# A change to a kernel

A Trainium2 kernel in raw Bass. Each change is traced through the code before it is run; then its result is given, and at the end why.

## The inputs

From the reference program:

~~~python
kernel_name = 'mk_adj_resnorm_d2_adj_r2_7b6e1e'
~~~

The reference program's inputs, by name, type and shape:

~~~text
x: float32 [2048, 512]
adj: float32 [2048, 2048]
L0_gnn_adj_scaling_factor: float32 []
L0_gnn_weight: float32 [512, 512]
L0_gnn_wgt_alpha: float32 []
L0_gnn_act_alpha: float32 []
L0_gnn_act_alpha2: float32 []
~~~

## The kernel

This version passes the check below. Parts that the changes do not touch are left out, as marked.

~~~python
from contextlib import ExitStack
import concourse.bass as bass
from concourse import mybir
F32 = mybir.dt.float32
F32R = mybir.dt.float32r
F16 = mybir.dt.float16
U8 = mybir.dt.uint8
I32 = mybir.dt.int32
ALU = mybir.AluOpType
ACT = mybir.ActivationFunctionType
AX = mybir.AxisListType
RMAX = bass.bass_isa.ReduceOp.max
RADD = bass.bass_isa.ReduceOp.add
P = 128
MAGIC = 1.5 * 2.0 ** 23
EXPONENT = 0x7F800000
TOP = 2.0 ** 14
ZS = 2.0 ** 11
US = 2.0 ** 5
EPS = 1e-5
BITS_A = 15.0
BITS_W = 7.0
SF, ALPHA_W, ALPHA_A, ALPHA_A2 = range(4)
def build(nc, x, adj, sf, weight, wgt_alpha, act_alpha, act_alpha2, out):
    N, F = x.shape
    NB = N // P
    FC = F // P
    J = 4
    NS = NB // J
    G = NB // 4
    H = NB // 2
    NZP = NB - J
    AT0 = 4
    LEAD = 3
    LN0 = 2
    RS0 = 1
    ST0 = 16
    WN = F * F
# ... lines 39 to 42 left out
    w_v = weight.rearrange("(c p) n -> p c n", p=P)
    out_blk = out.rearrange("(b p) f -> b p f", p=P)
    x1_d = nc.dram_tensor("x1_scratch", (NB, P, F), F32, kind="Internal").ap()
    u_d = nc.dram_tensor("u_scratch", (H, P, 2, F), F16, kind="Internal").ap()
    with ExitStack() as ctx:
        def sb(name, shape, dt):
            return ctx.enter_context(nc.sbuf_tensor(name, shape, dt))
        def sem(name):
            return ctx.enter_context(nc.semaphore(name))
# ... lines 52 to 54 left out
        q_sb = q_u[:, :, :, :].rearrange("p k t f -> p (k t) f")
        nat = sb("nat", [P, J, N], F32)
# ... lines 57 to 60 left out
        x1t = sb("x1t", [P, 2, F], F32)
        u_st = x1t[:, 0, :].bitcast(F16).rearrange("p (t f) -> p t f", t=2)
        dump = sb("dump", [P, N], U8)
        ident = sb("ident", [P, P], F32)
        par = sb("par", [P, 4], F32)
        parb = sb("parb", [P, 4], F32)
        pinv = sb("pinv", [P, 4], F32)
        c1 = sb("c1", [P, 1], F32)
        k2 = sb("k2", [P, 1], F32)
        wst = sb("wst", [P, 8], F32)
        rmax = sb("rmax", [P, J], F32)
        rmx = sb("rmx", [P, 3], F32)
# ... lines 73 to 76 left out
        c2 = sb("c2", [P, NS], F32)
        c4 = sb("c4", [P, NS], F32)
        rowsum = sb("rowsum", [P, NB], F32)
# ... lines 80 to 91 left out
        with nc.sbuf_tensor("wi", [P, FC, F], F32R) as wi, nc.sbuf_tensor("xit", [P, 2, 2, F], F32R) as xit:
# ... lines 93 to 95 left out
        xz = bb[:, :, :, :, :].rearrange("p a t k c -> p (a t k c)").bitcast(F32).rearrange(
            "p (s f) -> p s f", s=4)
        xr = at_hi[:, :, N // 2:N].bitcast(F32)
        t1 = at_lo[:, 2:4, N // 2:N].bitcast(F32)
        wr = at_lo[:, 6:6 + FC, N // 2:N].bitcast(F32)
        ps = ctx.enter_context(nc.psum_tensor("ps", [P, 8, 512], F32))
        OUT, XT, TB = 0, 2, 4
# ... lines 103 to 107 left out
        ld_w = sem("ld_w")
        ld_x = [sem(f"ld_x{g}") for g in range(G)]
        ld_nat = [sem(f"ld_nat{j}") for j in range(J)]
        ld_xe = [sem(f"ld_xe{i}") for i in range(2)]
        ld_xz = [sem(f"ld_xz{i}") for i in range(4)]
# ... lines 113 to 115 left out
        st_u = sem("st_u")
        par_all = sem("par_all")
        par_step = sem("par_step")
        w_step = sem("w_step")
        w_sum = sem("w_sum")
        w_tot = sem("w_tot")
        wi_done = sem("wi_done")
        x_clip = sem("x_clip")
        x_int = sem("x_int")
        xt_done = sem("xt_done")
        xh_done = sem("xh_done")
        xl_done = sem("xl_done")
        clip_done = sem("clip_done")
        q_done = sem("q_done")
        out_ready = sem("out_ready")
        out_free = sem("out_free")
        rmax_done = sem("rmax_done")
# ... lines 133 to 136 left out
        sc_done = sem("sc_done")
# ... lines 138 to 140 left out
        rs_done = sem("rs_done")
# ... lines 142 to 151 left out
        zp_done = sem("zp_done")
# ... lines 153 to 161 left out
        def bank(n):
            return ps[:, n % 2, :] if isinstance(n, int) else ps[:, bass.ds(n % 2, 1), :].rearrange("p a f -> p (a f)")
        N2, N3, N4 = NB, 2 * NB, 3 * NB
        block = ctx.enter_context(nc.Block())
        @block.sync
        def _(sp):
            sp.wait_ge(par_zero, 1)
            for i, a in enumerate((sf, wgt_alpha, act_alpha, act_alpha2)):
                sp.dma_start(par[0:1, i:i + 1], a.rearrange("(a b) -> a b", a=1)).then_inc(ld_par, 16)
            sp.dma_start(wr, w_v).then_inc(ld_w, 16)
            for g in range(G):
                sp.dma_start(xr[:, 4 * g:4 * g + 4, :], x_grp[g]).then_inc(ld_x[g], 16)
            for j in range(J):
                sp.dma_start(nat[:, j, :], adj_rows[j]).then_inc(ld_nat[j], 16)
            for i in range(2):
                sp.dma_start(xe[:, i, :], x_blk[i]).then_inc(ld_xe[i], 16)
            def store_x1(m, i):
                sp.wait_ge(ln_out, LN0 + m + 1)
                sp.dma_start(x1_d[m], x1t[:, i, :]).then_inc(st_x1[i], 16)
            def load_x(m, i):
                sp.wait_ge(out_free, N2 + m - 1)
                sp.dma_start(xe[:, i, :], x_blk[m]).then_inc(ld_xe[i], 16)
            with sp.Fori(0, NS - 1) as S:
                sp.wait_ge(at_done, AT0 + S * NB + NB)
                for j in range(J):
                    sp.wait_ge(rs_done, RS0 + S * J + j + 1)
                    sp.dma_start(nat[:, j, :], adj_rows[S * J + J + j]).then_inc(ld_nat[j], 16)
                for j in range(J):
                    load_x(S * J + j + 2, j % 2)
                    store_x1(S * J + j, j % 2)
            for h in range(2):
                sp.dma_start(sa[:, h, :, :], adj_half[h, :, :, 0:P]).then_inc(ld_sa[h], 16)
            for i in range(2):
                sp.wait_ge(st_x1[i], ST0 + 16 * (NZP // 2))
            for k in range(4):
                sp.dma_start(xz[:, k, :], x1_d[k]).then_inc(ld_xz[k], 16)
            for j in range(J):
                if j < 2:
                    load_x(NZP + j + 2, j % 2)
                store_x1(NZP + j, j % 2)
                if j < 2:
                    for i in range(4):
                        k = 4 * (j + 1) + i
                        sp.wait_ge(zp_done, k - 3)
                        sp.dma_start(xz[:, i, :], x1_d[k]).then_inc(ld_xz[i], 16)
            def load_half(i, h):
                sp.wait_ge(b_done, 2 * i + h - 1)
                sp.dma_start(sa[:, h, :, :], adj_half[h, :, :, bass.ts(i, P)]).then_inc(ld_sa[h], 16)
            with sp.Fori(1, H) as i:
                load_half(i, 0)
                load_half(i, 1)
            load_half(H, 0)
            load_half(H, 1)
            def store_u(i):
                sp.wait_ge(out_free, N3 + i + 1)
                sp.dma_start(u_d[i - H], u_st).then_inc(st_u, 16)
            with sp.Fori(H + 1, NB) as i:
                load_half(i, 0)
                load_half(i, 1)
                store_u(i - 1)
            for i in range(2):
                sp.wait_ge(st_x1[i], ST0 + 16 * (NB // 2))
                sp.dma_start(xe[:, i, :], x1_d[i]).then_inc(ld_xe[i], 16)
            sp.wait_ge(out_ready, N4)
            sp.wait_ge(st_u, ST0 + 16 * (H - 1))
            for k in range(H - 1):
                sp.dma_start(z[:, H + k, :, :], u_d[k]).then_inc(ld_u[k], 16)
            store_u(NB - 1)
            sp.wait_ge(st_u, ST0 + 16 * H)
            sp.dma_start(z[:, NB - 1, :, :], u_d[H - 1]).then_inc(ld_u[H - 1], 16)
            def final(m, b, i, more):
                sp.wait_ge(ln_out, LN0 + m + 1)
                sp.dma_start(out_blk[b], x1t[:, i, :]).then_inc(st_x1[i], 16)
                if more:
                    sp.wait_ge(out_free, N4 + b + 1)
                    sp.dma_start(xe[:, i, :], x1_d[b + 2]).then_inc(ld_xe[i], 16)
            with sp.Fori(0, NB // 2 - 1) as g:
                for i in range(2):
# ... lines 240 to 242 left out
            for i in range(2):
                sp.wait_ge(st_x1[i], ST0 + 16 * NB)
        @block.gpsimd
        def _(pool):
            nc.gpsimd.memset(par[:, :], 0.0).then_inc(par_zero, 1)
            nc.gpsimd.memset(ident[:, :], 0.0).then_inc(ident_zero, 1)
            nc.gpsimd.memset(cst[:, 0:1], EPS).then_inc(consts, 1)
            nc.gpsimd.memset(cst[:, 1:2], 0.0).then_inc(consts, 1)
            nc.gpsimd.memset(nhalf[:, :], -0.5).then_inc(consts, 1)
            nc.gpsimd.memset(mv[:, :, :], 0.0).then_inc(ln_out, LN0)
            nc.gpsimd.memset(colsum[:, :, :], 0.0).then_inc(at_done, AT0)
            for i in range(2):
                nc.gpsimd.memset(rv[:, i, :], 0.0).then_inc(st_x1[i], ST0)
            nc.gpsimd.memset(rmx[:, :], 0.0).then_inc(st_u, ST0)
            pool.wait_ge(ident_zero, 1)
            nc.gpsimd.affine_select(out=ident[:, :], in_=ident[:, :], compare_op=ALU.not_equal, fill=1.0,
                                    base=0, pattern=[[-1, P]], channel_multiplier=1).then_inc(ident_done, 1)
            pool.wait_ge(ld_par, 64)
            nc.gpsimd.partition_all_reduce(parb[:, :], par[:, :], P, RADD).then_inc(par_all, 1)
            pool.wait_ge(w_sum, 1)
            nc.gpsimd.partition_all_reduce(wst[:, 1:2], wst[:, 0:1], P, RADD).then_inc(w_tot, 1)
            pool.wait_ge(rs_done, RS0)
            nc.gpsimd.partition_all_reduce(wst[:, 4:5], wst[:, 3:4], P, RADD).then_inc(w_tot, 1)
            pool.wait_ge(w_step, 3)
            pool.wait_ge(consts, 3)
            nc.gpsimd.tensor_tensor(wst[:, 6:7], wst[:, 5:6], nhalf[:, 0:1], ALU.pow).then_inc(w_tot, 1)
            for g in range(G):
                pool.wait_ge(x_clip, g + 1)
                v = xr[:, 4 * g:4 * g + 4, :]
                nc.gpsimd.tensor_scalar(v, v, BITS_A, MAGIC, ALU.mult, ALU.add).then_inc(x_int, 1)
            for b in range(NB):
                pool.wait_ge(clip_done, b + 1)
                nc.gpsimd.tensor_scalar(q_sb[:, b, :], t1[:, b % 2, :], 1.0, -MAGIC, ALU.mult, ALU.add).then_inc(q_done, 1)
            def largest(S):
                pool.wait_ge(rmx_part, S + 1)
                nc.gpsimd.tensor_tensor(rmx[:, 2:3], rmx[:, 0:1], cst[:, 1:2], ALU.add).then_inc(rmx_copy, 1)
                pool.wait_ge(consts, 3)
                pool.wait_ge(rmx_copy, S + 1)
                nc.gpsimd.partition_all_reduce(rmx[:, 1:2], rmx[:, 2:3], P, RMAX).then_inc(rmx_all, 1)
            largest(0)
            def rstd(m, i):
                pool.wait_ge(mv_done, m + 1)
                nc.gpsimd.tensor_tensor(rv[:, i, 0:1], mv[:, i, 1:2], cst[:, 0:1], ALU.add).then_inc(ve_done, 1)
                pool.wait_ge(ve_done, m + 1)
                nc.gpsimd.tensor_tensor(rv[:, i, 1:2], rv[:, i, 0:1], nhalf[:, 0:1], ALU.pow).then_inc(rstd_done, 1)
                pool.wait_ge(consts, 3)
                pool.wait_ge(rstd_done, m + 1)
                nc.gpsimd.tensor_scalar(rv[:, i, 2:3], mv[:, i, 0:1], rv[:, i, 1:2], -1.0,
                                        ALU.mult, ALU.mult).then_inc(nmr_done, 1)
            with pool.Fori(0, NS - 1) as S:
                for j in range(J - 1):
                    rstd(S * J + j, j % 2)
                largest(S + 1)
                rstd(S * J + J - 1, (J - 1) % 2)
            pool.wait_ge(dg_step, NS + 6)
            nc.gpsimd.tensor_tensor(dpow[:, :], degm[:, :], nhalf[:, :], ALU.pow).then_inc(dg_pow, 1)
            for j in range(J):
                rstd(NZP + j, j % 2)
            with pool.Fori(0, NB // 2) as g:
                for i in range(2):
                    rstd(NB + 2 * g + i, i)
        @block.scalar
        def _(act):
            act.wait_ge(w_step, 2)
            nc.scalar.activation(dump[:, :].rearrange("p (c n) -> p c n", c=FC), wr, ACT.Square,
                                 accum_out=wst[:, 3:4]).then_inc(rs_done, RS0)
            def x_hi(b, i):
                act.wait_ge(xt_done, b + 1)
                if not isinstance(b, int) or b >= 2:
                    act.wait_ge(out_ready, b - 1)
                nc.scalar.activation(xit[:, i, 0, :], ps[:, XT + i, :], ACT.Copy, bias=-MAGIC).then_inc(xh_done, 1)
            def relu(b, i):
                act.wait_ge(out_ready, b + 1)
                if not isinstance(b, int) or b >= 2:
                    act.wait_ge(q_done, b - 1)
                else:
                    act.wait_ge(par_step, 4)
                nc.scalar.activation(t1[:, i, :], ps[:, OUT + i, :], ACT.Relu, scale=c1[:, 0:1]).then_inc(out_free, 1)
            x_hi(0, 0)
            x_hi(1, 1)
# ... lines 323 to 328 left out
            relu(NB - 1, 1)
            def at_high(S, k):
                act.wait_ge(tb_ready, S * NB + k + 1)
                nc.scalar.activation(at_hi[:, k, bass.ts(S, J * P)], ps[:, TB + k % 4, :], ACT.Copy,
                                     scale=s_a[:, bass.ds(S, 1)],
                                     accum_out=colsum[:, k, bass.ds(S, 1)]).then_inc(ah_done, 1)
            def sum_rows(S, j):
                act.wait_ge(ld_nat[j], 16 * S + 16)
                act.wait_ge(rs_done, RS0 + S * J + j)
                nc.scalar.activation(dump[:, :], nat[:, j, :], ACT.Copy,
                                     accum_out=rowsum[:, bass.ds(S * J + j, 1)]).then_inc(rs_done, 1)
            def normalise(m, i, used):
                act.wait_ge(nmr_done, m + 1)
                act.wait_ge(st_x1[i], used)
                nc.scalar.activation(x1t[:, i, :], ts[:, i, :], ACT.Identity, scale=rv[:, i, 1:2],
                                     bias=rv[:, i, 2:3]).then_inc(ln_out, 1)
            with act.Fori(0, NS - 1) as S:
                act.wait_ge(sc_done, S + 1)
                for k in range(NB):
                    at_high(S, k)
                sum_rows(S, 0)
                sum_rows(S, 1)
                for j in range(J):
                    normalise(S * J + j, j % 2, ST0 + 32 * S + 16 * (j // 2))
                    if j == 0:
                        sum_rows(S, 2)
                        sum_rows(S, 3)
            act.wait_ge(sc_done, NS)
            for k in range(NB):
                at_high(NS - 1, k)
            for j in range(J):
                sum_rows(NS - 1, j)
            def z_back(k):
                act.wait_ge(ld_xz[k % 4], 16 * (k // 4) + 16)
                nc.scalar.activation(z[:, k, 0, :], xz[:, k % 4, :], ACT.Copy, scale=dz[:, k:k + 1]).then_inc(zph, 1)
            def z_here(j):
                k = NZP + j
                act.wait_ge(ln_out, LN0 + k + 1)
                nc.scalar.activation(z[:, k, 0, :], x1t[:, j % 2, :], ACT.Copy, scale=dz[:, k:k + 1]).then_inc(zdh, 1)
            def last_norm(j):
                if j >= 2:
                    act.wait_ge(zd_done, j - 1)
                normalise(NZP + j, j % 2, ST0 + 16 * ((NZP + j) // 2))
            def b_high(i, h, diagonal):
                if diagonal:
                    act.wait_ge(diag, i + 1)
                else:
                    act.wait_ge(add2, 2 * i + h + 1)
                if not isinstance(i, int) or i > 0:
                    if h == 0:
                        act.wait_ge(half_used, i)
                    else:
                        act.wait_ge(out_ready, N3 + i)
                nc.scalar.activation(bb[:, h, 0, :, :], sa[:, h, :, :], ACT.Copy, scale=bsc[:, 2:3]).then_inc(bh_done, 1)
            def u_high(i, dst):
                act.wait_ge(out_ready, N3 + i + 1)
                nc.scalar.activation(dst, bank(i), ACT.Copy, scale=eu[:, bass.ds(i, 1)]).then_inc(uh_done, 1)
            def u_staged(i):
                act.wait_ge(st_u, 16 * (i - H) + 16)
                u_high(i, u_st[:, 0, :])
            last_norm(0)
            act.wait_ge(dg_done, 1)
            act.wait_ge(at_done, AT0 + NS * NB)
            for k in range(0, 4):
                z_back(k)
            last_norm(1)
            z_here(0)
            for k in range(4, 8):
                z_back(k)
            last_norm(2)
            z_here(1)
            for k in range(8, NZP):
                z_back(k)
            z_here(2)
            act.wait_ge(zp_done, NZP)
            b_high(0, 0, True)
            b_high(0, 1, False)
            last_norm(3)
            z_here(3)
            with act.Fori(1, H) as i:
                b_high(i, 0, True)
# ... lines 410 to 413 left out
            b_high(H, 1, True)
            act.wait_ge(zd_done, J)
            act.wait_ge(st_x1[0], ST0 + 16 * (NB // 2))
            with act.Fori(H + 1, NB) as i:
                b_high(i, 0, False)
                u_staged(i - 1)
                b_high(i, 1, True)
            u_staged(NB - 1)
            act.wait_ge(st_u, 16 * H + ST0)
            with act.Fori(0, NB // 2) as g:
                for i in range(2):
                    normalise(NB + 2 * g + i, i, ST0 + 16 * (NB // 2) + 16 * g)
        @block.vector
        def _(dve):
            def step(s, n, ins):
                ins.then_inc(s, 1)
                dve.wait_ge(s, n)
            dve.wait_ge(ld_w, 16)
            nc.vector.tensor_reduce(wst[:, 0:1], wr, AX.XY, ALU.add).then_inc(w_sum, 1)
            dve.wait_ge(par_all, 1)
            step(par_step, 1, nc.vector.reciprocal(pinv[:, :], parb[:, :]))
            nc.vector.tensor_scalar(c1[:, :], parb[:, ALPHA_A:ALPHA_A + 1], 1.0 / BITS_A,
                                    parb[:, ALPHA_W:ALPHA_W + 1], ALU.mult, ALU.mult).then_inc(par_step, 1)
            nc.vector.tensor_scalar(k2[:, :], parb[:, ALPHA_A2:ALPHA_A2 + 1], 1.0 / BITS_A,
                                    parb[:, SF:SF + 1], ALU.mult, ALU.mult).then_inc(par_step, 1)
            dve.wait_ge(par_step, 3)
            nc.vector.tensor_scalar(c1[:, :], c1[:, :], pinv[:, ALPHA_A2:ALPHA_A2 + 1], BITS_A / BITS_W,
                                    ALU.mult, ALU.mult).then_inc(par_step, 1)
            nc.vector.tensor_scalar(k2[:, :], k2[:, :], pinv[:, SF:SF + 1], None, ALU.mult).then_inc(par_step, 1)
            dve.wait_ge(w_tot, 1)
            step(w_step, 1, nc.vector.tensor_scalar(wst[:, 2:3], wst[:, 1:2], -1.0 / WN, None, ALU.mult))
            step(w_step, 2, nc.vector.tensor_scalar(wr, wr, wst[:, 2:3], None, ALU.add))
            def clip_x(g):
                dve.wait_ge(ld_x[g], 16)
                v = xr[:, 4 * g:4 * g + 4, :]
                nc.vector.tensor_scalar(v, v, pinv[:, ALPHA_A:ALPHA_A + 1], 1.0, ALU.mult, ALU.min).then_inc(x_clip, 1)
            dve.wait_ge(w_tot, 2)
            nc.vector.tensor_scalar(wst[:, 5:6], wst[:, 4:5], 1.0 / (WN - 1), None, ALU.mult).then_inc(w_step, 1)
            clip_x(0)
            dve.wait_ge(w_tot, 3)
            step(w_step, 4, nc.vector.tensor_scalar(wst[:, 7:8], wst[:, 6:7], pinv[:, ALPHA_W:ALPHA_W + 1], None, ALU.mult))
            step(w_step, 5, nc.vector.tensor_scalar(wr, wr, wst[:, 7:8], 1.0, ALU.mult, ALU.min))
            step(w_step, 6, nc.vector.tensor_scalar(wr, wr, -1.0, BITS_W, ALU.max, ALU.mult))
            nc.vector.tensor_scalar(wi[:, :, :], wr, MAGIC, -MAGIC, ALU.add, ALU.add).then_inc(wi_done, 1)
            for g in range(1, G):
                clip_x(g)
            def x_lo(b, i):
                dve.wait_ge(xh_done, b + 1)
                nc.vector.scalar_tensor_tensor(out=xit[:, i, 1, :], in0=ps[:, XT + i, :], scalar=-MAGIC,
                                               in1=xit[:, i, 0, :].bitcast(F32), op0=ALU.add,
                                               op1=ALU.subtract).then_inc(xl_done, 1)
            def clip(b, i):
                dve.wait_ge(out_free, b + 1)
                nc.vector.tensor_scalar(t1[:, i, :], t1[:, i, :], BITS_A, MAGIC, ALU.min, ALU.add).then_inc(clip_done, 1)
            x_lo(0, 0)
            x_lo(1, 1)
            clip(0, 0)
            with dve.Fori(1, NB // 2) as g:
                x_lo(2 * g, 0)
                clip(2 * g - 1, 1)
                x_lo(2 * g + 1, 1)
                clip(2 * g, 0)
            clip(NB - 1, 1)
            def row_max(S, j):
                dve.wait_ge(ld_nat[j], 16 * S + 16)
                nc.vector.tensor_reduce(rmax[:, j:j + 1], nat[:, j, :], AX.X, ALU.max,
                                        apply_absolute_value=True).then_inc(rmax_done, 1)
            def scales(S):
                def col(t):
                    return t[:, bass.ds(S, 1)]
                dve.wait_ge(rmax_done, J * S + J)
                nc.vector.tensor_reduce(rmx[:, 0:1], rmax[:, :], AX.X, ALU.max).then_inc(rmx_part, 1)
                dve.wait_ge(rmx_all, S + 1)
                step(sc_step, 2 * S + 1, nc.vector.tensor_scalar(
                    col(pow2).bitcast(I32), rmx[:, 1:2].bitcast(I32), EXPONENT, None, ALU.bitwise_and))
                step(sc_step, 2 * S + 2, nc.vector.tensor_scalar(
                    col(inv_a), col(pow2), 2.0 ** -100, 1.0 / TOP, ALU.max, ALU.mult))
                nc.vector.reciprocal(col(s_a), col(inv_a))
                nc.vector.tensor_scalar(col(c2), col(inv_a), k2[:, 0:1], None, ALU.mult)
                nc.vector.tensor_scalar(col(c4), col(inv_a), 1.0 / US, None, ALU.mult).then_inc(sc_done, 1)
            def at_low(S, k):
                dve.wait_ge(ah_done, S * NB + k + 1)
                nc.vector.scalar_tensor_tensor(out=at_lo[:, k, bass.ts(S, J * P)], in0=ps[:, TB + k % 4, :],
                                               scalar=s_a[:, bass.ds(S, 1)], in1=at_hi[:, k, bass.ts(S, J * P)],
                                               op0=ALU.mult, op1=ALU.subtract).then_inc(at_done, 1)
            def moments(m, n, i, scale):
                dve.wait_ge(out_ready, n + 1)
                dve.wait_ge(ld_xe[i], 16 * (m // 2) + 16)
                dve.wait_ge(ln_out, LN0 + m - 1)
                nc.vector.scalar_tensor_tensor(out=ts[:, i, :], in0=ps[:, OUT + i, :], scalar=scale,
                                               in1=xe[:, i, :], op0=ALU.mult, op1=ALU.add).then_inc(out_free, 1)
                dve.wait_ge(out_free, n + 1)
                nc.vector.bn_stats(bst[:, :], ts[:, i, :]).then_inc(bs_done, 1)
                dve.wait_ge(consts, 3)
                dve.wait_ge(bs_done, m + 1)
                nc.vector.bn_aggr(mv[:, i, :], bst[:, :]).then_inc(mv_done, 1)
            for j in range(J):
                row_max(0, j)
            scales(0)
            with dve.Fori(0, NS - 1) as S:
                for k in range(NB):
                    at_low(S, k)
                for j in range(J):
                    if j == J - 1:
                        for jj in range(J):
                            row_max(S + 1, jj)
                        scales(S + 1)
                    moments(S * J + j, N2 + S * J + j, j % 2, c2[:, bass.ds(S, 1)])
            for k in range(NB):
                at_low(NS - 1, k)
            step(dg_step, 1, nc.vector.tensor_reduce(bsc[:, 0:1], pow2[:, :], AX.X, ALU.max))
            step(dg_step, 2, nc.vector.tensor_scalar(bsc[:, 0:1], bsc[:, 0:1], 4.0, 2.0, ALU.mult, ALU.add))
            step(dg_step, 3, nc.vector.tensor_scalar(bsc[:, 3:4].bitcast(I32), bsc[:, 0:1].bitcast(I32),
# ... lines 527 to 529 left out
            for S in range(NS):
                if S == 0:
                    dve.wait_ge(rs_done, RS0 + NB)
                nc_in1 = rowsum[:, :] if S == 0 else deg[:, :]
                step(dg_step, 5 + S, nc.vector.scalar_tensor_tensor(
                    out=deg[:, :], in0=colsum[:, :, S], scalar=inv_a[:, S:S + 1], in1=nc_in1,
                    op0=ALU.mult, op1=ALU.add))
            step(dg_step, 9, nc.vector.tensor_scalar(deg[:, :], deg[:, :], 0.5, 1.0, ALU.mult, ALU.add))
            nc.vector.tensor_scalar(degm[:, :], deg[:, :], 1e-30, None, ALU.max).then_inc(dg_step, 1)
            moments(NZP, N2 + NZP, 0, c2[:, NS - 1:NS])
            dve.wait_ge(dg_pow, 1)
# ... lines 541 to 544 left out
            def z_back(k):
                dve.wait_ge(zph, k + 1)
                nc.vector.scalar_tensor_tensor(out=z[:, k, 1, :], in0=xz[:, k % 4, :], scalar=dz[:, k:k + 1],
                                               in1=z[:, k, 0, :], op0=ALU.mult, op1=ALU.subtract).then_inc(zp_done, 1)
            def z_here(j):
                k = NZP + j
                dve.wait_ge(zdh, j + 1)
                nc.vector.scalar_tensor_tensor(out=z[:, k, 1, :], in0=x1t[:, j % 2, :], scalar=dz[:, k:k + 1],
                                               in1=z[:, k, 0, :], op0=ALU.mult, op1=ALU.subtract).then_inc(zd_done, 1)
            def add_half(i, h, diagonal):
                n = 2 * i + h
                S = i // J
                inv = inv_a[:, bass.ds(S, 1)]
                dve.wait_ge(ld_sa[h], 16 * i + 16)
                nc.vector.scalar_tensor_tensor(out=sa[:, h, :, :], in0=at_hi[:, H * h:H * h + H, bass.ts(i, P)],
                                               scalar=inv, in1=sa[:, h, :, :], op0=ALU.mult,
                                               op1=ALU.add).then_inc(add1, 1)
                dve.wait_ge(add1, n + 1)
                nc.vector.scalar_tensor_tensor(out=sa[:, h, :, :], in0=at_lo[:, H * h:H * h + H, bass.ts(i, P)],
                                               scalar=inv, in1=sa[:, h, :, :], op0=ALU.mult,
                                               op1=ALU.add).then_inc(add2, 1)
                if diagonal:
                    dve.wait_ge(add2, n + 1)
                    d = sa[:, h, bass.ds(i - H * h, 1), :].rearrange("p a c -> p (a c)")
                    nc.vector.scalar_tensor_tensor(out=d, in0=ident[:, :], scalar=2.0, in1=d, op0=ALU.mult,
                                                   op1=ALU.add).then_inc(diag, 1)
            def b_low(i, h):
                dve.wait_ge(bh_done, 2 * i + h + 1)
                nc.vector.scalar_tensor_tensor(out=bb[:, h, 1, :, :], in0=sa[:, h, :, :], scalar=bsc[:, 2:3],
                                               in1=bb[:, h, 0, :, :], op0=ALU.mult,
                                               op1=ALU.subtract).then_inc(b_done, 1)
            def u_low(i, hi, lo):
                dve.wait_ge(uh_done, i + 1)
                nc.vector.scalar_tensor_tensor(out=lo, in0=bank(i), scalar=eu[:, bass.ds(i, 1)], in1=hi,
                                               op0=ALU.mult, op1=ALU.subtract).then_inc(out_free, 1)
            for k in range(0, 4):
                z_back(k)
            moments(NZP + 1, N2 + NZP + 1, 1, c2[:, NS - 1:NS])
            z_here(0)
            for k in range(4, 8):
                z_back(k)
            moments(NZP + 2, N2 + NZP + 2, 0, c2[:, NS - 1:NS])
            z_here(1)
            for k in range(8, NZP):
                z_back(k)
            z_here(2)
            add_half(0, 0, True)
            add_half(0, 1, False)
            b_low(0, 0)
            b_low(0, 1)
            moments(NB - 1, N2 + NB - 1, 1, c2[:, NS - 1:NS])
            z_here(3)
            def strip(i, first, hi, lo):
                add_half(i, 0, first)
                add_half(i, 1, not first)
                b_low(i, 0)
                u_low(i - 1, hi, lo)
                b_low(i, 1)
            def u_block(i, t):
                return q_u[:, bass.ds(i, 1), t, :].rearrange("p a f -> p (a f)")
# ... lines 605 to 616 left out
            def turn_x(b):
                if b % 4 == 0:
                    pe.wait_ge(x_int, b // 4 + 1)
                if b >= 2:
                    pe.wait_ge(xl_done, b - 1)
                for c in range(FC):
                    mm = nc.tensor.transpose(ps[:, XT + b % 2, c * P:(c + 1) * P], xr[:, b, c * P:(c + 1) * P],
                                             ident[:, :])
                mm.then_inc(xt_done, 1)
            def times_w(b):
                pe.wait_ge(xl_done, b + 1)
                if b == 0:
                    pe.wait_ge(wi_done, 1)
                if b >= 2:
                    pe.wait_ge(out_free, b - 1)
                for c in range(FC):
                    for t in range(2):
                        mm = nc.tensor.matmul(ps[:, OUT + b % 2, :], xit[:, b % 2, t, c * P:(c + 1) * P],
                                              wi[:, c, :], start=(c + t == 0), stop=(c == FC - 1 and t == 1))
                mm.then_inc(out_ready, 1)
# ... lines 637 to 641 left out
            def turn_adj(S, k):
                pe.wait_ge(at_done, S * NB + k + 1)
                for j in range(J):
                    if k == 0:
                        pe.wait_ge(ld_nat[j], 16 * S + 16)
                    mm = nc.tensor.transpose(ps[:, TB + k % 4, j * P:(j + 1) * P], nat[:, j, k * P:(k + 1) * P],
                                             ident[:, :])
                mm.then_inc(tb_ready, 1)
# ... lines 650 to 666 left out
            def times_z(i):
                pe.wait_ge(out_free, N3 + i - 1)
                for h in range(2):
                    pe.wait_ge(b_done, 2 * i + h + 1)
                    for kk in range(H):
                        k = h * H + kk
                        if isinstance(i, int) and k >= NZP:
                            pe.wait_ge(zd_done, k - NZP + 1)
                        for a, t in ((0, 0), (0, 1), (1, 0)):
                            mm = nc.tensor.matmul(bank(i), bb[:, h, a, kk, :], z[:, k, t, :],
                                                  start=(k == 0 and a + t == 0), stop=(k == NB - 1 and a == 1))
                    mm.then_inc(half_used if h == 0 else out_ready, 1)
# ... lines 679 to 699 left out
_INS = ["x", "adj", "L0_gnn_adj_scaling_factor", "L0_gnn_weight", "L0_gnn_wgt_alpha", "L0_gnn_act_alpha",
        "L0_gnn_act_alpha2"]
def kernel(**inputs):
# ... lines 703 to 708 left out
    for name in _INS:
        a = _np.ascontiguousarray(inputs[name])
        arrays[f"in_{name}_dram"] = a
        args.append(nc.dram_tensor(f"in_{name}_dram", a.shape, _mybir.dt.from_np(a.dtype), kind="ExternalInput").ap())
    args.append(nc.dram_tensor("out_0_dram", inputs["x"].shape, _mybir.dt.float32, kind="ExternalOutput").ap())
# ... lines 714 to 717 left out
~~~

## The check

Each version is built for the chip and then run in the instruction-level simulator with its race detector on. The run must end, and the outputs must be finite and agree with the reference within bounds. A version can fail by a data race, a semaphore race, a deadlock, NaN or inf, wrong values, a read of memory that it has not written, or a refusal by the build. The simulator fills memory that was never written with NaN and refuses most reads of bytes that still belong to an earlier tile.

## Change 1, to the kernel above

~~~diff
--- before.py
+++ after.py
@@ -32,6 +32,7 @@
     NZP = NB - J
     AT0 = 4
     LEAD = 3
+    G0 = 3
     LN0 = 2
     RS0 = 1
     ST0 = 16
@@ -61,6 +62,7 @@
         x1t = sb("x1t", [P, 2, F], F32)
         u_st = x1t[:, 0, :].bitcast(F16).rearrange("p (t f) -> p t f", t=2)
         dump = sb("dump", [P, N], U8)
+        wbn = dump[:, 0:24 * FC].bitcast(F32).rearrange("p (c s) -> p c s", c=FC)
         ident = sb("ident", [P, P], F32)
         par = sb("par", [P, 4], F32)
         parb = sb("parb", [P, 4], F32)
@@ -117,7 +119,8 @@
         par_all = sem("par_all")
         par_step = sem("par_step")
         w_step = sem("w_step")
-        w_sum = sem("w_sum")
+        w_stat = sem("w_stat")
+        w_mom = sem("w_mom")
         w_tot = sem("w_tot")
         wi_done = sem("wi_done")
         x_clip = sem("x_clip")
@@ -165,10 +168,10 @@
         block = ctx.enter_context(nc.Block())
         @block.sync
         def _(sp):
+            sp.dma_start(wr, w_v).then_inc(ld_w, 16)
             sp.wait_ge(par_zero, 1)
             for i, a in enumerate((sf, wgt_alpha, act_alpha, act_alpha2)):
                 sp.dma_start(par[0:1, i:i + 1], a.rearrange("(a b) -> a b", a=1)).then_inc(ld_par, 16)
-            sp.dma_start(wr, w_v).then_inc(ld_w, 16)
             for g in range(G):
                 sp.dma_start(xr[:, 4 * g:4 * g + 4, :], x_grp[g]).then_inc(ld_x[g], 16)
             for j in range(J):
@@ -181,53 +184,57 @@
             def load_x(m, i):
                 sp.wait_ge(out_free, N2 + m - 1)
                 sp.dma_start(xe[:, i, :], x_blk[m]).then_inc(ld_xe[i], 16)
-            with sp.Fori(0, NS - 1) as S:
+            def superblock(S, first):
                 sp.wait_ge(at_done, AT0 + S * NB + NB)
                 for j in range(J):
                     sp.wait_ge(rs_done, RS0 + S * J + j + 1)
                     sp.dma_start(nat[:, j, :], adj_rows[S * J + J + j]).then_inc(ld_nat[j], 16)
-                for j in range(J):
+                for j in range(J - 1):
                     load_x(S * J + j + 2, j % 2)
                     store_x1(S * J + j, j % 2)
+                load_x(S * J + J + 1, 1)
+                store_x1(S * J + J - 1, 1)
+            superblock(0, True)
+            with sp.Fori(1, NS - 1) as S:
+                superblock(S, False)
             for h in range(2):
                 sp.dma_start(sa[:, h, :, :], adj_half[h, :, :, 0:P]).then_inc(ld_sa[h], 16)
             for i in range(2):
                 sp.wait_ge(st_x1[i], ST0 + 16 * (NZP // 2))
             for k in range(4):
                 sp.dma_start(xz[:, k, :], x1_d[k]).then_inc(ld_xz[k], 16)
-            for j in range(J):
-                if j < 2:
-                    load_x(NZP + j + 2, j % 2)
-                store_x1(NZP + j, j % 2)
-                if j < 2:
-                    for i in range(4):
-                        k = 4 * (j + 1) + i
-                        sp.wait_ge(zp_done, k - 3)
-                        sp.dma_start(xz[:, i, :], x1_d[k]).then_inc(ld_xz[i], 16)
+            def reload(k):
+                sp.wait_ge(zp_done, k - 3)
+                sp.dma_start(xz[:, k % 4, :], x1_d[k]).then_inc(ld_xz[k % 4], 16)
+            load_x(NZP + 2, 0)
+            store_x1(NZP, 0)
+            for k in range(4, NZP):
+                reload(k)
+            load_x(NB - 1, 1)
+            store_x1(NZP + 1, 1)
+            store_x1(NZP + 2, 0)
             def load_half(i, h):
                 sp.wait_ge(b_done, 2 * i + h - 1)
                 sp.dma_start(sa[:, h, :, :], adj_half[h, :, :, bass.ts(i, P)]).then_inc(ld_sa[h], 16)
-            with sp.Fori(1, H) as i:
+            load_half(1, 0)
+            load_half(1, 1)
+            store_x1(NB - 1, 1)
+            with sp.Fori(2, H) as i:
                 load_half(i, 0)
                 load_half(i, 1)
             load_half(H, 0)
             load_half(H, 1)
-            def store_u(i):
-                sp.wait_ge(out_free, N3 + i + 1)
-                sp.dma_start(u_d[i - H], u_st).then_inc(st_u, 16)
             with sp.Fori(H + 1, NB) as i:
                 load_half(i, 0)
                 load_half(i, 1)
-                store_u(i - 1)
             for i in range(2):
                 sp.wait_ge(st_x1[i], ST0 + 16 * (NB // 2))
                 sp.dma_start(xe[:, i, :], x1_d[i]).then_inc(ld_xe[i], 16)
             sp.wait_ge(out_ready, N4)
-            sp.wait_ge(st_u, ST0 + 16 * (H - 1))
+            sp.wait_ge(st_u, 16 * (H - 1))
             for k in range(H - 1):
                 sp.dma_start(z[:, H + k, :, :], u_d[k]).then_inc(ld_u[k], 16)
-            store_u(NB - 1)
-            sp.wait_ge(st_u, ST0 + 16 * H)
+            sp.wait_ge(st_u, 16 * H)
             sp.dma_start(z[:, NB - 1, :, :], u_d[H - 1]).then_inc(ld_u[H - 1], 16)
             def final(m, b, i, more):
                 sp.wait_ge(ln_out, LN0 + m + 1)
@@ -251,35 +258,36 @@
             nc.gpsimd.memset(nhalf[:, :], -0.5).then_inc(consts, 1)
             nc.gpsimd.memset(mv[:, :, :], 0.0).then_inc(ln_out, LN0)
             nc.gpsimd.memset(colsum[:, :, :], 0.0).then_inc(at_done, AT0)
+            nc.gpsimd.memset(rowsum[:, :], 0.0).then_inc(rs_done, RS0)
             for i in range(2):
                 nc.gpsimd.memset(rv[:, i, :], 0.0).then_inc(st_x1[i], ST0)
-            nc.gpsimd.memset(rmx[:, :], 0.0).then_inc(st_u, ST0)
             pool.wait_ge(ident_zero, 1)
             nc.gpsimd.affine_select(out=ident[:, :], in_=ident[:, :], compare_op=ALU.not_equal, fill=1.0,
                                     base=0, pattern=[[-1, P]], channel_multiplier=1).then_inc(ident_done, 1)
             pool.wait_ge(ld_par, 64)
             nc.gpsimd.partition_all_reduce(parb[:, :], par[:, :], P, RADD).then_inc(par_all, 1)
-            pool.wait_ge(w_sum, 1)
-            nc.gpsimd.partition_all_reduce(wst[:, 1:2], wst[:, 0:1], P, RADD).then_inc(w_tot, 1)
-            pool.wait_ge(rs_done, RS0)
-            nc.gpsimd.partition_all_reduce(wst[:, 4:5], wst[:, 3:4], P, RADD).then_inc(w_tot, 1)
+            pool.wait_ge(w_mom, 1)
+            nc.gpsimd.partition_all_reduce(wst[:, 3:4], wst[:, 0:1], P, RADD).then_inc(w_tot, 1)
             pool.wait_ge(w_step, 3)
+            nc.gpsimd.partition_all_reduce(wst[:, 4:5], wst[:, 2:3], P, RADD).then_inc(w_tot, 1)
+            pool.wait_ge(w_step, 4)
             pool.wait_ge(consts, 3)
             nc.gpsimd.tensor_tensor(wst[:, 6:7], wst[:, 5:6], nhalf[:, 0:1], ALU.pow).then_inc(w_tot, 1)
             for g in range(G):
                 pool.wait_ge(x_clip, g + 1)
                 v = xr[:, 4 * g:4 * g + 4, :]
                 nc.gpsimd.tensor_scalar(v, v, BITS_A, MAGIC, ALU.mult, ALU.add).then_inc(x_int, 1)
-            for b in range(NB):
-                pool.wait_ge(clip_done, b + 1)
-                nc.gpsimd.tensor_scalar(q_sb[:, b, :], t1[:, b % 2, :], 1.0, -MAGIC, ALU.mult, ALU.add).then_inc(q_done, 1)
             def largest(S):
                 pool.wait_ge(rmx_part, S + 1)
                 nc.gpsimd.tensor_tensor(rmx[:, 2:3], rmx[:, 0:1], cst[:, 1:2], ALU.add).then_inc(rmx_copy, 1)
                 pool.wait_ge(consts, 3)
                 pool.wait_ge(rmx_copy, S + 1)
                 nc.gpsimd.partition_all_reduce(rmx[:, 1:2], rmx[:, 2:3], P, RMAX).then_inc(rmx_all, 1)
-            largest(0)
+            for b in range(NB):
+                pool.wait_ge(clip_done, b + 1)
+                nc.gpsimd.tensor_scalar(q_sb[:, b, :], t1[:, b % 2, :], 1.0, -MAGIC, ALU.mult, ALU.add).then_inc(q_done, 1)
+                if b == 2 * (G0 + J - 1):
+                    largest(0)
             def rstd(m, i):
                 pool.wait_ge(mv_done, m + 1)
                 nc.gpsimd.tensor_tensor(rv[:, i, 0:1], mv[:, i, 1:2], cst[:, 0:1], ALU.add).then_inc(ve_done, 1)
@@ -298,14 +306,14 @@
             nc.gpsimd.tensor_tensor(dpow[:, :], degm[:, :], nhalf[:, :], ALU.pow).then_inc(dg_pow, 1)
             for j in range(J):
                 rstd(NZP + j, j % 2)
+            with pool.Fori(H, NB) as i:
+                pool.wait_ge(out_free, N3 + i + 1)
+                pool.dma_start(u_d[i - H], u_st).then_inc(st_u, 16)
             with pool.Fori(0, NB // 2) as g:
                 for i in range(2):
                     rstd(NB + 2 * g + i, i)
         @block.scalar
         def _(act):
-            act.wait_ge(w_step, 2)
-            nc.scalar.activation(dump[:, :].rearrange("p (c n) -> p c n", c=FC), wr, ACT.Square,
-                                 accum_out=wst[:, 3:4]).then_inc(rs_done, RS0)
             def x_hi(b, i):
                 act.wait_ge(xt_done, b + 1)
                 if not isinstance(b, int) or b >= 2:
@@ -342,20 +350,25 @@
                 act.wait_ge(st_x1[i], used)
                 nc.scalar.activation(x1t[:, i, :], ts[:, i, :], ACT.Identity, scale=rv[:, i, 1:2],
                                      bias=rv[:, i, 2:3]).then_inc(ln_out, 1)
-            with act.Fori(0, NS - 1) as S:
+            def split_adj(S, first):
                 act.wait_ge(sc_done, S + 1)
                 for k in range(NB):
                     at_high(S, k)
+                    if k == 3 * NB // 4 - 1 and not first:
+                        normalise(S * J - 1, (J - 1) % 2, ST0 + 32 * S - 16)
+            def superblock(S, first):
+                split_adj(S, first)
                 sum_rows(S, 0)
                 sum_rows(S, 1)
-                for j in range(J):
+                for j in range(J - 1):
                     normalise(S * J + j, j % 2, ST0 + 32 * S + 16 * (j // 2))
                     if j == 0:
                         sum_rows(S, 2)
                         sum_rows(S, 3)
-            act.wait_ge(sc_done, NS)
-            for k in range(NB):
-                at_high(NS - 1, k)
+            superblock(0, True)
+            with act.Fori(1, NS - 1) as S:
+                superblock(S, False)
+            split_adj(NS - 1, False)
             for j in range(J):
                 sum_rows(NS - 1, j)
             def z_back(k):
@@ -384,25 +397,23 @@
                 act.wait_ge(out_ready, N3 + i + 1)
                 nc.scalar.activation(dst, bank(i), ACT.Copy, scale=eu[:, bass.ds(i, 1)]).then_inc(uh_done, 1)
             def u_staged(i):
-                act.wait_ge(st_u, 16 * (i - H) + 16)
+                act.wait_ge(st_u, 16 * (i - H))
                 u_high(i, u_st[:, 0, :])
             last_norm(0)
             act.wait_ge(dg_done, 1)
             act.wait_ge(at_done, AT0 + NS * NB)
-            for k in range(0, 4):
+            for k in range(0, 8):
                 z_back(k)
             last_norm(1)
             z_here(0)
-            for k in range(4, 8):
+            for k in range(8, NZP):
                 z_back(k)
             last_norm(2)
             z_here(1)
-            for k in range(8, NZP):
-                z_back(k)
-            z_here(2)
             act.wait_ge(zp_done, NZP)
             b_high(0, 0, True)
             b_high(0, 1, False)
+            z_here(2)
             last_norm(3)
             z_here(3)
             with act.Fori(1, H) as i:
@@ -414,12 +425,15 @@
             b_high(H, 1, True)
             act.wait_ge(zd_done, J)
             act.wait_ge(st_x1[0], ST0 + 16 * (NB // 2))
-            with act.Fori(H + 1, NB) as i:
+            b_high(H + 1, 0, False)
+            u_high(H, u_st[:, 0, :])
+            b_high(H + 1, 1, True)
+            with act.Fori(H + 2, NB) as i:
                 b_high(i, 0, False)
                 u_staged(i - 1)
                 b_high(i, 1, True)
             u_staged(NB - 1)
-            act.wait_ge(st_u, 16 * H + ST0)
+            act.wait_ge(st_u, 16 * H)
             with act.Fori(0, NB // 2) as g:
                 for i in range(2):
                     normalise(NB + 2 * g + i, i, ST0 + 16 * (NB // 2) + 16 * g)
@@ -429,7 +443,10 @@
                 ins.then_inc(s, 1)
                 dve.wait_ge(s, n)
             dve.wait_ge(ld_w, 16)
-            nc.vector.tensor_reduce(wst[:, 0:1], wr, AX.XY, ALU.add).then_inc(w_sum, 1)
+            for c in range(FC):
+                nc.vector.bn_stats(wbn[:, c, :], wr[:, c, :]).then_inc(w_stat, 1)
+            dve.wait_ge(w_stat, FC)
+            nc.vector.bn_aggr(wst[:, 0:2], wbn[:, :, :].rearrange("p c s -> p (c s)")).then_inc(w_mom, 1)
             dve.wait_ge(par_all, 1)
             step(par_step, 1, nc.vector.reciprocal(pinv[:, :], parb[:, :]))
             nc.vector.tensor_scalar(c1[:, :], parb[:, ALPHA_A:ALPHA_A + 1], 1.0 / BITS_A,
@@ -441,39 +458,25 @@
                                     ALU.mult, ALU.mult).then_inc(par_step, 1)
             nc.vector.tensor_scalar(k2[:, :], k2[:, :], pinv[:, SF:SF + 1], None, ALU.mult).then_inc(par_step, 1)
             dve.wait_ge(w_tot, 1)
-            step(w_step, 1, nc.vector.tensor_scalar(wst[:, 2:3], wst[:, 1:2], -1.0 / WN, None, ALU.mult))
-            step(w_step, 2, nc.vector.tensor_scalar(wr, wr, wst[:, 2:3], None, ALU.add))
+            step(w_step, 1, nc.vector.tensor_scalar(wst[:, 3:4], wst[:, 3:4], -1.0 / P, None, ALU.mult))
+            step(w_step, 2, nc.vector.tensor_scalar(wst[:, 2:3], wst[:, 0:1], wst[:, 3:4], None, ALU.add))
+            nc.vector.scalar_tensor_tensor(out=wst[:, 2:3], in0=wst[:, 2:3], scalar=wst[:, 2:3],
+                                           in1=wst[:, 1:2], op0=ALU.mult, op1=ALU.add).then_inc(w_step, 1)
             def clip_x(g):
                 dve.wait_ge(ld_x[g], 16)
                 v = xr[:, 4 * g:4 * g + 4, :]
                 nc.vector.tensor_scalar(v, v, pinv[:, ALPHA_A:ALPHA_A + 1], 1.0, ALU.mult, ALU.min).then_inc(x_clip, 1)
             dve.wait_ge(w_tot, 2)
-            nc.vector.tensor_scalar(wst[:, 5:6], wst[:, 4:5], 1.0 / (WN - 1), None, ALU.mult).then_inc(w_step, 1)
+            nc.vector.tensor_scalar(wst[:, 5:6], wst[:, 4:5], WN / (WN - 1.0) / P, None, ALU.mult).then_inc(w_step, 1)
             clip_x(0)
             dve.wait_ge(w_tot, 3)
-            step(w_step, 4, nc.vector.tensor_scalar(wst[:, 7:8], wst[:, 6:7], pinv[:, ALPHA_W:ALPHA_W + 1], None, ALU.mult))
-            step(w_step, 5, nc.vector.tensor_scalar(wr, wr, wst[:, 7:8], 1.0, ALU.mult, ALU.min))
-            step(w_step, 6, nc.vector.tensor_scalar(wr, wr, -1.0, BITS_W, ALU.max, ALU.mult))
+            step(w_step, 5, nc.vector.tensor_scalar(wst[:, 7:8], wst[:, 6:7], pinv[:, ALPHA_W:ALPHA_W + 1], BITS_W,
+                                                    ALU.mult, ALU.mult))
+            step(w_step, 6, nc.vector.tensor_scalar(wr, wr, wst[:, 3:4], wst[:, 7:8], ALU.add, ALU.mult))
+            step(w_step, 7, nc.vector.tensor_scalar(wr, wr, BITS_W, -BITS_W, ALU.min, ALU.max))
             nc.vector.tensor_scalar(wi[:, :, :], wr, MAGIC, -MAGIC, ALU.add, ALU.add).then_inc(wi_done, 1)
             for g in range(1, G):
                 clip_x(g)
-            def x_lo(b, i):
-                dve.wait_ge(xh_done, b + 1)
-                nc.vector.scalar_tensor_tensor(out=xit[:, i, 1, :], in0=ps[:, XT + i, :], scalar=-MAGIC,
-                                               in1=xit[:, i, 0, :].bitcast(F32), op0=ALU.add,
-                                               op1=ALU.subtract).then_inc(xl_done, 1)
-            def clip(b, i):
-                dve.wait_ge(out_free, b + 1)
-                nc.vector.tensor_scalar(t1[:, i, :], t1[:, i, :], BITS_A, MAGIC, ALU.min, ALU.add).then_inc(clip_done, 1)
-            x_lo(0, 0)
-            x_lo(1, 1)
-            clip(0, 0)
-            with dve.Fori(1, NB // 2) as g:
-                x_lo(2 * g, 0)
-                clip(2 * g - 1, 1)
-                x_lo(2 * g + 1, 1)
-                clip(2 * g, 0)
-            clip(NB - 1, 1)
             def row_max(S, j):
                 dve.wait_ge(ld_nat[j], 16 * S + 16)
                 nc.vector.tensor_reduce(rmax[:, j:j + 1], nat[:, j, :], AX.X, ALU.max,
@@ -491,6 +494,35 @@
                 nc.vector.reciprocal(col(s_a), col(inv_a))
                 nc.vector.tensor_scalar(col(c2), col(inv_a), k2[:, 0:1], None, ALU.mult)
                 nc.vector.tensor_scalar(col(c4), col(inv_a), 1.0 / US, None, ALU.mult).then_inc(sc_done, 1)
+            def x_lo(b, i):
+                dve.wait_ge(xh_done, b + 1)
+                nc.vector.scalar_tensor_tensor(out=xit[:, i, 1, :], in0=ps[:, XT + i, :], scalar=-MAGIC,
+                                               in1=xit[:, i, 0, :].bitcast(F32), op0=ALU.add,
+                                               op1=ALU.subtract).then_inc(xl_done, 1)
+            def clip(b, i):
+                dve.wait_ge(out_free, b + 1)
+                nc.vector.tensor_scalar(t1[:, i, :], t1[:, i, :], BITS_A, MAGIC, ALU.min, ALU.add).then_inc(clip_done, 1)
+            x_lo(0, 0)
+            x_lo(1, 1)
+            clip(0, 0)
+            def pair(g):
+                x_lo(2 * g, 0)
+                clip(2 * g - 1, 1)
+                x_lo(2 * g + 1, 1)
+                clip(2 * g, 0)
+            with dve.Fori(1, G0) as g:
+                pair(g)
+            for j in range(J):
+                dve.wait_ge(ld_nat[j], 16)
+            with dve.Fori(G0, G0 + J) as g:
+                pair(g)
+                nc.vector.tensor_reduce(rmax[:, bass.ds(g - G0, 1)],
+                                        nat[:, bass.ds(g - G0, 1), :].rearrange("p a n -> p (a n)"), AX.X,
+                                        ALU.max, apply_absolute_value=True).then_inc(rmax_done, 1)
+            scales(0)
+            with dve.Fori(G0 + J, NB // 2) as g:
+                pair(g)
+            clip(NB - 1, 1)
             def at_low(S, k):
                 dve.wait_ge(ah_done, S * NB + k + 1)
                 nc.vector.scalar_tensor_tensor(out=at_lo[:, k, bass.ts(S, J * P)], in0=ps[:, TB + k % 4, :],
@@ -507,20 +539,24 @@
                 dve.wait_ge(consts, 3)
                 dve.wait_ge(bs_done, m + 1)
                 nc.vector.bn_aggr(mv[:, i, :], bst[:, :]).then_inc(mv_done, 1)
-            for j in range(J):
-                row_max(0, j)
-            scales(0)
-            with dve.Fori(0, NS - 1) as S:
+            def split_adj(S, first):
                 for k in range(NB):
                     at_low(S, k)
-                for j in range(J):
-                    if j == J - 1:
-                        for jj in range(J):
-                            row_max(S + 1, jj)
-                        scales(S + 1)
+                    if k == NB // 2 - 1 and not first:
+                        moments(S * J - 1, N2 + S * J - 1, (J - 1) % 2, c2[:, bass.ds(S - 1, 1)])
+            def superblock(S, first):
+                split_adj(S, first)
+                at = 0
+                for j, rows in ((0, 1), (1, 2), (2, 1)):
                     moments(S * J + j, N2 + S * J + j, j % 2, c2[:, bass.ds(S, 1)])
-            for k in range(NB):
-                at_low(NS - 1, k)
+                    for jj in range(at, at + rows):
+                        row_max(S + 1, jj)
+                    at += rows
+                scales(S + 1)
+            superblock(0, True)
+            with dve.Fori(1, NS - 1) as S:
+                superblock(S, False)
+            split_adj(NS - 1, False)
             step(dg_step, 1, nc.vector.tensor_reduce(bsc[:, 0:1], pow2[:, :], AX.X, ALU.max))
             step(dg_step, 2, nc.vector.tensor_scalar(bsc[:, 0:1], bsc[:, 0:1], 4.0, 2.0, ALU.mult, ALU.add))
             step(dg_step, 3, nc.vector.tensor_scalar(bsc[:, 3:4].bitcast(I32), bsc[:, 0:1].bitcast(I32),
@@ -577,27 +613,25 @@
                 dve.wait_ge(uh_done, i + 1)
                 nc.vector.scalar_tensor_tensor(out=lo, in0=bank(i), scalar=eu[:, bass.ds(i, 1)], in1=hi,
                                                op0=ALU.mult, op1=ALU.subtract).then_inc(out_free, 1)
-            for k in range(0, 4):
+            for k in range(0, 8):
                 z_back(k)
             moments(NZP + 1, N2 + NZP + 1, 1, c2[:, NS - 1:NS])
             z_here(0)
-            for k in range(4, 8):
+            for k in range(8, NZP):
                 z_back(k)
+            add_half(0, 0, True)
+            add_half(0, 1, False)
             moments(NZP + 2, N2 + NZP + 2, 0, c2[:, NS - 1:NS])
             z_here(1)
-            for k in range(8, NZP):
-                z_back(k)
-            z_here(2)
-            add_half(0, 0, True)
-            add_half(0, 1, False)
             b_low(0, 0)
             b_low(0, 1)
+            z_here(2)
             moments(NB - 1, N2 + NB - 1, 1, c2[:, NS - 1:NS])
             z_here(3)
             def strip(i, first, hi, lo):
                 add_half(i, 0, first)
+                b_low(i, 0)
                 add_half(i, 1, not first)
-                b_low(i, 0)
                 u_low(i - 1, hi, lo)
                 b_low(i, 1)
             def u_block(i, t):
~~~

### Trace

1. Hunks in order.
 - Setup: constant `G0 = 3`; `wbn`, an F32 view of `dump` bytes 0 to 24*FC; `w_sum` becomes `w_stat` and `w_mom`.
 - SP: weight load first; `superblock` peeled, fourth store of each block last; `reload(k)`; the `xz`, `xe`, `x1t` and `sa` traffic reordered; `store_u` gone; `st_u` waits lose ST0.
 - Pool: `rowsum` memset increments `rs_done`; `rmx` memset gone; weight statistics reordered in `wst`; `largest(0)` inside the q loop; u stores issued here.
 - ACT: Square gone; `normalise` of block 4S-1 moved into `split_adj`; tail reordered; u loop peeled.
 - DVE: `bn_stats` path; row maxima inside the x pairs; `moments` of block 4S-1 moved; tail and `strip` reordered.

2. Shapes. The old `dump` view "p (c n)" against `wr` gives FC*F = N. Four `z_back` groups, `dg_step` 5+S then 9, and one 512-column bank fit F=512, FC=4, N=2048, NB=16, NS=4, H=8, NZP=12. `wbn` is 96 of the 2048 bytes per partition, six floats per chunk. No real SBUF growth.

3. Weight statistics. Are the formulas and counts right? `bn_aggr` writes mean and variance to `wst[:, 0:2]`, and w_mom=1. Pool sums means into column 3 (w_tot=1). DVE step 1 makes -mean, step 2 puts the deviation in column 2, and the third op makes d*d+var (w_step=3). Pool sums to column 4 (w_tot=2); DVE scales by WN/(WN-1)/P into column 5 (w_step=4); Pool waits 4 and writes column 6 (w_tot=3); DVE steps 5, 6, 7 follow. With equal chunks this is the unbiased variance. (w-mean)*rstd/alpha*7 clipped to ±7 equals clipping to ±1 and multiplying by 7, to rounding. Both pointer scalars in step 6 are F32 and so have the same dtype, as the Trainium skill asks of two [P, 1] scalars in one instruction. `pinv` was waited for through `par_step`. Values agree.

4. Can `dump` collide? The first ACT writer is `sum_rows(0, 0)`, after `sc_done` 1. DVE reaches `scales(0)` only after w_tot 1, which Pool gives after w_mom, so `bn_aggr` has finished reading `wbn`. The w_stat wait of FC covers the write before the read. Ordered.

5. Removed blocks. `rs_done` got its first count from the Square; now the `rowsum` memset gives RS0=1, and `sum_rows(0,0)` waits for 1 before writing `rowsum`. The `rmx` memset served nothing: column 0 is written by DVE, 2 by the Pool copy, 1 by the all-reduce, each before its read. `w_sum` has no remaining printed user.

6. Does `largest(0)` deadlock? Pool enters it after b=12, needing clip_done 13. DVE before `scales(0)` runs clip(0), pairs 1 and 2, then pairs 3 to 6; pair(6) clips 11 and 12, making 13. rmax_done is 4. DVE waits rmx_all 1 and Pool supplies it without needing clip(13). The loop resumes with pair(7) and clip(15).

7. A consequence: formerly `scales(0)` followed all q conversions; now blocks 13 to 15 convert later. `relu(15)` waits q_done 14, covering blocks 0 to 13. For blocks 14 and 15 the aggregation matmul needs its own q_done wait. Those PE lines (650 to 666) are left out, so this stays undecided. For `t1`, `at_low` overwrites it only from S=2 on, after Pool's later `rstd` work has been consumed.

8. Superblocks. DVE at S=0: at_low 0..15, moments 0, row_max 0, moments 1, row_max 1 and 2, moments 2, row_max 3, scales(1). At S=1 moments(3) follows at_low(7). Pool order is rstd 0,1,2, largest(1), rstd 3: it matches. ACT normalises 3 after at_high(11). Does that block? at_low(7) needs ah_done of k=7 only, and moments(3) follows it, so ACT at k=11 waits on work that can proceed. The used count is ST0+32-16 = ST0+16 for one earlier odd store (block 1): right. At S=3, block 11: ST0+80, odd stores 1,3,5,7,9: right.

9. SP for S=0: nat loads wait rs_done 2..5. ACT sums rows 2 and 3 after normalise(0), which needs only moments(0). Then load_x 2,3,4 with stores 0,1,2, then load_x(5) waiting moments(3), then store 3. moments(5) needs ln_out of block 3, given in the same split. At S=2, the last loads are 12 and 13, as the tail needs. The nat load waits the full at_done of its block, so PE and row_max reads are over. The PE lines for times of q are left out; the printed counts close no cycle.

10. Tail. ACT: z_back 0..7, last_norm(1), z_here(0), z_back 8..11, last_norm(2), z_here(1), b_high(0,·), z_here(2), last_norm(3). SP: load 14, store 12, reload 4..11 (zp_done 1..8), load 15, stores 13 and 14. DVE gives zp_done 8 before moments(13), so reload(11) is released. moments(14) comes after both add_half(0,·), which wait only on sa loads; ACT z_here(1) follows normalise(14); b_low then meets bh_done 1 and 2. last_norm(3) waits zd_done 2 and ST0+112 (store 13, already issued). b_high writes `bb`, which aliases `xz`, after zp_done 12. load_half(1,·) waits b_done 1 and 2, both before moments(15), so store 15 behind them is not blocked.

11. `strip` order: b_low(i,0) now precedes add_half(i,1). b_high(i,0) needs diag or add2 2i+1 and half_used i; PE's first half of i-1 needs b_done 2i-1 and out_free N3+i-2, both from earlier strips. b_high(i,1) needs add2 2i+2, issued before u_low without ACT help. No cycle with either ACT order in the left-out lines 410 to 413. The sa reload at b_done 2i+1 follows ACT's read through bh_done.

12. u stores. st_u now starts at 0. u_high(8) has no st_u wait but follows st_x1[0] = ST0+128 and zd_done 4, so x1t[0] is free. u_staged(9) waits 16, u_staged(15) waits 112, the end 128. Pool stores i at out_free N3+i+1, given by u_low(i), which followed uh_done i+1; one store is in flight at a time, so the skill's warning about two DMAs sharing a semaphore does not bite. The copy is F16 to F16 and plain, legal from GpSimd. Pool's later rstd needs the final-phase moments, which come after. SP waits 112 and 128 before reading `u_d`.

13. Weighing. Every printed count matches and every alias is ordered. The riskiest access whose closing is printed is the Pool store of `u_st`, closed by `act.wait_ge(st_u, 16 * (i - H))`. The one open point is the unprinted PE wait on q_done for blocks 14 and 15. A pass is expected; a data race there is the main alternative.

Verdict before the run: it passes the check (chance of passing: 82 in 100).

### Result

The version passed the check.

## Why change 1 passed

A near version deadlocked:

~~~text
DeadlockException: Deadlock detected!
simulate(): machine quiescent with 16 timeline(s) still parked — deadlock:
  Core 0: DVE waits for PL, PL waits for DVE.
  The program has branches, so an instruction said to be still to come may never run.
  Core 0: DVE is stuck at I-1299 (TensorScalarPtr, kernel.py:486): rmx_all (Sem151) is 0 and must be >= 1. PL I-421 (PartitionAllReduce, kernel.py:288) would add 1, 
~~~

From that version to this one (the hunks that bear on the fault; 4 others are left out):

~~~diff
--- before.py
+++ after.py
@@ -33,4 +33,5 @@
     AT0 = 4
     LEAD = 3
+    G0 = 3
     LN0 = 2
     RS0 = 1
@@ -278,7 +278,4 @@
                 v = xr[:, 4 * g:4 * g + 4, :]
                 nc.gpsimd.tensor_scalar(v, v, BITS_A, MAGIC, ALU.mult, ALU.add).then_inc(x_int, 1)
-            for b in range(NB):
-                pool.wait_ge(clip_done, b + 1)
-                nc.gpsimd.tensor_scalar(q_sb[:, b, :], t1[:, b % 2, :], 1.0, -MAGIC, ALU.mult, ALU.add).then_inc(q_done, 1)
             def largest(S):
                 pool.wait_ge(rmx_part, S + 1)
@@ -287,5 +284,9 @@
                 pool.wait_ge(rmx_copy, S + 1)
                 nc.gpsimd.partition_all_reduce(rmx[:, 1:2], rmx[:, 2:3], P, RMAX).then_inc(rmx_all, 1)
-            largest(0)
+            for b in range(NB):
+                pool.wait_ge(clip_done, b + 1)
+                nc.gpsimd.tensor_scalar(q_sb[:, b, :], t1[:, b % 2, :], 1.0, -MAGIC, ALU.mult, ALU.add).then_inc(q_done, 1)
+                if b == 2 * (G0 + J - 1):
+                    largest(0)
             def rstd(m, i):
                 pool.wait_ge(mv_done, m + 1)
@@ -507,5 +511,4 @@
                 x_lo(2 * g + 1, 1)
                 clip(2 * g, 0)
-            G0 = 3
             with dve.Fori(1, G0) as g:
                 pair(g)
~~~

The easiest place to break is where `scales(0)` now sits between x pairs. DVE has then run `clip(0)` and pairs 1 to 6, so `clip_done` is 13, and it parks on `dve.wait_ge(rmx_all, S + 1)`. The first count of `rmx_all` comes from Pool's `largest(0)`.

Pool keeps `if b == 2 * (G0 + J - 1):` inside its q loop. With G0=3 and J=4 that is b=12, whose wait is `clip_done` 13: exactly what DVE has given. Pool then runs `largest(0)`, DVE goes on to pair 7 and `clip(15)`, and Pool finishes blocks 13 to 15.

The near version had the whole `for b in range(NB)` loop before `largest(0)`. At b=13 Pool needs `clip_done` 14, which only `clip(13)` in pair 7 gives, behind the parked DVE. The message fits: DVE is stuck with `rmx_all` at 0, and PL I-421, the all-reduce, would add 1. That Pool sits at `clip_done` 14 is worked out from the code, since the message is cut off before Pool's own wait. The rule comes from the code: each queue passes its waits in program order. The other differing lines were not tested alone (not run).

On a chip. No chip run of this version is shown, and a pass in the simulator leaves that open.

The trace in hindsight. Step 6 decided it: 13 clips before `scales(0)` against `largest(0)` after b=12 recounts correctly.

Step 2, "Four z_back groups": the kernel before the change has three, 0 to 4, 4 to 8 and 8 to NZP.

Step 5, "The `rmx` memset served nothing": it added ST0=16 to `st_u`, which the old waits counted; step 12 has the new counts right.

Step 11, "issued before u_low without ACT help": `add_half(i, 1)` now stands behind `b_low(i, 0)`, which waits `bh_done` 2i+1 from ACT. `b_high(i, 0)` stands first in the printed ACT loop, so no cycle forms there.

Steps 7, 9 and 11 rest partly on left-out lines. The pass settles the `q_done` doubt of steps 7 and 13 for the simulator only.

To carry over. When a producer-consumer handshake is moved into the middle of another loop shared by two queues, count what each queue has given when it first parks, and check that the other queue reaches the answering instruction with that count and no more.
